# Overlapping the final residual stage with the last chunks: a second landing pair in the weight staging buffer, the last two outputs finished on VectorE, and an earlier sum-of-squares matmul

A Trainium2 kernel in raw Bass, reviewed for correctness before it was run.

## The reference

~~~python
import numpy as np
import jax
import jax.numpy as jnp
def _softmax(x, axis=-1):
    return jax.nn.softmax(x, axis=axis)
def _gelu(x):
    return jax.nn.gelu(x, approximate=True)
def _silu(x):
    return jax.nn.silu(x)
def _sigmoid(x):
    return jax.nn.sigmoid(x)
def _layernorm(x, axis=-1, eps=1e-05):
    m = jnp.mean(x, axis=axis, keepdims=True)
    v = jnp.var(x, axis=axis, keepdims=True)
    return (x - m) / jnp.sqrt(v + eps)
def _scatter_add(tgt, idx, src, axis=0):
    return tgt.at[idx].add(src)
def _segment_sum(src, seg, n):
    return jax.ops.segment_sum(src, seg, n)
kernel_name = 'mk_recurrent_d1_jaxref_r8_78caa7'
def setup_inputs(seed: int=0):
    np.random.seed(seed)
    _w = jnp.asarray
    def _L0_attn_setup():
        import jax, jax.numpy as jnp
        import numpy as np
        from jax import lax
        H = 64
        P = 64
        N = 128
        G = 8
        K = 4
        D_MODEL = 512
        I = H * P
        GN = G * N
        CONV_DIM = I + 2 * GN
        PROJ = I + CONV_DIM + H
        EPS = 1e-05
        GROUP_SIZE = I // G
        def _reference_tuple_inner(hidden_states, in_proj_w, conv_weight, conv_bias, dt_bias, A_log, D, norm_weight, out_proj_w):
            B, L, _ = hidden_states.shape
            proj = jnp.einsum('bld,pd->blp', hidden_states, in_proj_w)
            gate = proj[..., :I]
            hbc = proj[..., I:I + CONV_DIM]
            dt = proj[..., -H:]
            pad = jnp.pad(hbc, ((0, 0), (K - 1, 0), (0, 0)))
            conv = conv_bias
            for k in range(K):
                conv = conv + pad[:, k:k + L, :] * conv_weight[:, k]
            xBC = jax.nn.silu(conv)
            x = xBC[..., :I].reshape(B, L, H, P)
            Bm = xBC[..., I:I + GN].reshape(B, L, G, N)
            Cm = xBC[..., I + GN:].reshape(B, L, G, N)
            hpg = H // G
            B_h = jnp.repeat(Bm, hpg, axis=2)
            C_h = jnp.repeat(Cm, hpg, axis=2)
            dt_p = jax.nn.softplus(dt + dt_bias)
            A = -jnp.exp(A_log)
            dA = jnp.exp(dt_p * A)
            dtx = dt_p[..., None] * x
            def step(state, inp):
                dA_t, dtx_t, B_t, C_t = inp
                state = state * dA_t[..., None, None] + dtx_t[..., None] * B_t[:, :, None, :]
                y_t = jnp.einsum('bhpn,bhn->bhp', state, C_t)
                return (state, y_t)
            xs = (jnp.moveaxis(dA, 1, 0), jnp.moveaxis(dtx, 1, 0), jnp.moveaxis(B_h, 1, 0), jnp.moveaxis(C_h, 1, 0))
            state0 = jnp.zeros((B, H, P, N), jnp.float32)
            final_state, ys = lax.scan(step, state0, xs)
            y = jnp.moveaxis(ys, 0, 1) + x * D[None, None, :, None]
            y = y.reshape(B, L, I)
            yg = y.reshape(B, L, G, GROUP_SIZE)
            var = jnp.mean(yg * yg, axis=-1, keepdims=True)
            yn = (yg * lax.rsqrt(var + EPS)).reshape(B, L, I) * norm_weight
            yn = yn * jax.nn.silu(gate)
            out = jnp.einsum('bli,di->bld', yn, out_proj_w)
            conv_state_new = jnp.moveaxis(hbc[:, L - (K - 1):, :], 1, 2)
            return (out, conv_state_new, final_state)
        key = jax.random.key(seed)
        ks = jax.random.split(key, 6)
        B, L = (2, 256)
        s = 0.02
        return {'hidden_states': jax.random.normal(ks[0], (B, L, D_MODEL), jnp.float32), 'in_proj_w': jax.random.normal(ks[1], (PROJ, D_MODEL), jnp.float32) * s, 'conv_weight': jax.random.normal(ks[2], (CONV_DIM, K), jnp.float32) * s, 'conv_bias': jnp.zeros((CONV_DIM,), jnp.float32), 'dt_bias': jnp.ones((H,), jnp.float32), 'A_log': jnp.log(jnp.arange(1, H + 1, dtype=jnp.float32)), 'D': jnp.ones((H,), jnp.float32), 'norm_weight': jnp.ones((I,), jnp.float32), 'out_proj_w': jax.random.normal(ks[3], (D_MODEL, I), jnp.float32) * s}
    _L0_attn_in = _L0_attn_setup()
    def _L0_ffn_setup():
        import jax, jax.numpy as jnp
        import numpy as np
        B_, S, D_IN, D_OUT = (4, 256, 512, 512)
        N, RANK, ALPHA = (8, 16, 32)
        SCALE = ALPHA / RANK
        key = jax.random.key(seed)
        kx, ka, kb, kw, kbias = jax.random.split(key, 5)
        x = jax.random.normal(kx, (B_, S, D_IN), dtype=jnp.float32)
        lora_A = jax.random.normal(ka, (N, RANK, D_IN), dtype=jnp.float32) * (1.0 / np.sqrt(D_IN))
        lora_B = jax.random.normal(kb, (N, D_OUT, RANK), dtype=jnp.float32) * (1.0 / np.sqrt(RANK))
        W = jax.random.normal(kw, (D_OUT, D_IN), dtype=jnp.float32) * (1.0 / np.sqrt(D_IN))
        bias = jax.random.normal(kbias, (D_OUT,), dtype=jnp.float32) * 0.01
        lora_weights = jnp.full((N,), 1.0 / N, dtype=jnp.float32)
        return {'x': x, 'lora_A': lora_A, 'lora_B': lora_B, 'W': W, 'bias': bias, 'lora_weights': lora_weights}
    _L0_ffn_in = _L0_ffn_setup()
    _d = {'L0_attn_hidden_states': _L0_attn_in['hidden_states'], 'L0_attn_in_proj_w': _L0_attn_in['in_proj_w'], 'L0_attn_conv_weight': _L0_attn_in['conv_weight'], 'L0_attn_conv_bias': _L0_attn_in['conv_bias'], 'L0_attn_dt_bias': _L0_attn_in['dt_bias'], 'L0_attn_A_log': _L0_attn_in['A_log'], 'L0_attn_D': _L0_attn_in['D'], 'L0_attn_norm_weight': _L0_attn_in['norm_weight'], 'L0_attn_out_proj_w': _L0_attn_in['out_proj_w'], 'L0_ffn_lora_A': _L0_ffn_in['lora_A'], 'L0_ffn_lora_B': _L0_ffn_in['lora_B'], 'L0_ffn_W': _L0_ffn_in['W'], 'L0_ffn_bias': _L0_ffn_in['bias'], 'L0_ffn_lora_weights': _L0_ffn_in['lora_weights']}
    _x0 = _d['L0_attn_hidden_states']
    _d['L0_attn_hidden_states'] = jax.random.normal(jax.random.fold_in(jax.random.key(seed), 1), (2, 1024, 512), dtype=_x0.dtype)
    del _x0
    return _d
def reference(L0_attn_hidden_states, L0_attn_in_proj_w, L0_attn_conv_weight, L0_attn_conv_bias, L0_attn_dt_bias, L0_attn_A_log, L0_attn_D, L0_attn_norm_weight, L0_attn_out_proj_w, L0_ffn_lora_A, L0_ffn_lora_B, L0_ffn_W, L0_ffn_bias, L0_ffn_lora_weights):
    def _L0_attn_ref(hidden_states, in_proj_w, conv_weight, conv_bias, dt_bias, A_log, D, norm_weight, out_proj_w):
        import jax, jax.numpy as jnp
        import numpy as np
        from jax import lax
        H = 64
        P = 64
        N = 128
        G = 8
        K = 4
        D_MODEL = 512
        I = H * P
        GN = G * N
        CONV_DIM = I + 2 * GN
        PROJ = I + CONV_DIM + H
        EPS = 1e-05
        GROUP_SIZE = I // G
        def _reference_tuple_inner(hidden_states, in_proj_w, conv_weight, conv_bias, dt_bias, A_log, D, norm_weight, out_proj_w):
            B, L, _ = hidden_states.shape
            proj = jnp.einsum('bld,pd->blp', hidden_states, in_proj_w)
            gate = proj[..., :I]
            hbc = proj[..., I:I + CONV_DIM]
            dt = proj[..., -H:]
            pad = jnp.pad(hbc, ((0, 0), (K - 1, 0), (0, 0)))
            conv = conv_bias
            for k in range(K):
                conv = conv + pad[:, k:k + L, :] * conv_weight[:, k]
            xBC = jax.nn.silu(conv)
            x = xBC[..., :I].reshape(B, L, H, P)
            Bm = xBC[..., I:I + GN].reshape(B, L, G, N)
            Cm = xBC[..., I + GN:].reshape(B, L, G, N)
            hpg = H // G
            B_h = jnp.repeat(Bm, hpg, axis=2)
            C_h = jnp.repeat(Cm, hpg, axis=2)
            dt_p = jax.nn.softplus(dt + dt_bias)
            A = -jnp.exp(A_log)
            dA = jnp.exp(dt_p * A)
            dtx = dt_p[..., None] * x
            def step(state, inp):
                dA_t, dtx_t, B_t, C_t = inp
                state = state * dA_t[..., None, None] + dtx_t[..., None] * B_t[:, :, None, :]
                y_t = jnp.einsum('bhpn,bhn->bhp', state, C_t)
                return (state, y_t)
            xs = (jnp.moveaxis(dA, 1, 0), jnp.moveaxis(dtx, 1, 0), jnp.moveaxis(B_h, 1, 0), jnp.moveaxis(C_h, 1, 0))
            state0 = jnp.zeros((B, H, P, N), jnp.float32)
            final_state, ys = lax.scan(step, state0, xs)
            y = jnp.moveaxis(ys, 0, 1) + x * D[None, None, :, None]
            y = y.reshape(B, L, I)
            yg = y.reshape(B, L, G, GROUP_SIZE)
            var = jnp.mean(yg * yg, axis=-1, keepdims=True)
            yn = (yg * lax.rsqrt(var + EPS)).reshape(B, L, I) * norm_weight
            yn = yn * jax.nn.silu(gate)
            out = jnp.einsum('bli,di->bld', yn, out_proj_w)
            conv_state_new = jnp.moveaxis(hbc[:, L - (K - 1):, :], 1, 2)
            return (out, conv_state_new, final_state)
        return _reference_tuple_inner(hidden_states, in_proj_w, conv_weight, conv_bias, dt_bias, A_log, D, norm_weight, out_proj_w)[0]
    def _L0_ffn_ref(x, lora_A, lora_B, W, bias, lora_weights):
        import jax, jax.numpy as jnp
        import numpy as np
        B_, S, D_IN, D_OUT = (4, 256, 512, 512)
        N, RANK, ALPHA = (8, 16, 32)
        SCALE = ALPHA / RANK
        h = jnp.einsum('bsd,nrd->nbsr', x, lora_A)
        coef = (SCALE * lora_weights)[:, None, None]
        lora_out = jnp.einsum('nbsr,nor->bso', h, lora_B * coef)
        base = jnp.einsum('bsd,od->bso', x, W) + bias
        return base + lora_out
    x = L0_attn_hidden_states
    xn = _layernorm(x, axis=-1)
    s = _L0_attn_ref(xn, L0_attn_in_proj_w, L0_attn_conv_weight, L0_attn_conv_bias, L0_attn_dt_bias, L0_attn_A_log, L0_attn_D, L0_attn_norm_weight, L0_attn_out_proj_w)
    g = _silu(_L0_ffn_ref(xn, L0_ffn_lora_A, L0_ffn_lora_B, L0_ffn_W, L0_ffn_bias, L0_ffn_lora_weights))
    x = x + s * g
    return x
_drawn_inputs = setup_inputs
def setup_inputs(seed=0):
    import zlib
    import numpy as np
    out = dict(_drawn_inputs(seed))
    spreads = {'L0_attn_conv_bias': (0.0, 0.1),
     'L0_attn_dt_bias': (1.0, 0.6),
     'L0_attn_D': (1.0, 0.2),
     'L0_attn_norm_weight': (1.0, 0.2),
     'L0_ffn_lora_weights': (0.125, 0.2)}
    factors = {'L0_attn_A_log': 64.0, 'L0_ffn_bias': 24.674}
    for name, (base, spread) in spreads.items():
        noise = np.random.default_rng([zlib.crc32(name.encode()), seed]).standard_normal(out[name].shape)
        drawn = base * np.exp(spread * noise) if base else spread * noise
        out[name] = jnp.asarray(drawn.astype(out[name].dtype))
    for name, factor in factors.items():
        out[name] = (out[name] * factor).astype(out[name].dtype)
    return out
~~~

## The kernel before

This version passed the check below.

Parts that the change does not touch are left out, as marked.

~~~python
from contextlib import ExitStack
import concourse.bass as bass
from concourse import mybir
F32 = mybir.dt.float32
F32R = mybir.dt.float32r
ALU = mybir.AluOpType
ACT = mybir.ActivationFunctionType
P = 128
BATCH, SEQ, DM = 2, 1024, 512
HEADS, HD, NS, GROUPS, TAPS = 64, 64, 128, 8, 4
INNER = HEADS * HD
GC = INNER // GROUPS
GH = HEADS // GROUPS
CONV = INNER + 2 * GROUPS * NS
KT = DM // P
XT = GC // P
MT = XT + 2
BLK = 512
NCH = SEQ // P
CPB = BLK // P
NBLK = SEQ // BLK
LORA_N, LORA_R = 8, 16
LORA_SCALE = 32 / 16
EPS = 1e-5
A_LOG_MAX = 88.7
EXP_ZERO = -200.0
NB = GROUPS * NBLK * BATCH
N = NB * CPB
TOK = BATCH * NCH
LAG = 4
DRAIN = 2
STEPS = TOK + LAG
TURN = N // 2 - NCH + 1
# ... lines 34 to 60 left out
    nb, r = i // CPB + 1, i % CPB
    return nb * MT + 2 * r if r < CPB - 1 and nb < NB else None
def taps_done(k):
    return (TAPS - 1) * (k + 1)
def tile_of(k):
    nb, at = divmod(k, MT)
    m = tile_order(nb)[at]
    g, blk = nb // NBLK % GROUPS, nb % NBLK
    return nb, m, blk, g * MT + m
def finished(i):
    u = i - DRAIN
    return u // (NCH * GROUPS) * NCH + u % NCH if u >= 0 and group(u) % GROUPS == GROUPS - 1 else None
def heads_bc(ap, n=HD):
    return ap.unsqueeze(2).to_broadcast([P, GH, n])
def by_head(ap):
    return ap.rearrange("p (h c) -> p h c", h=GH)
def build(nc, hidden, w_in_t, conv_w, conv_b, dt_bias, a_log, d_skip, norm_w, w_out_t,
          lora_a, lora_b_t, w_ffn_t, ffn_bias, lora_w, out):
    ctx = ExitStack()
    with ctx:
        def sb(name, shape, dt=F32):
            return ctx.enter_context(nc.sbuf_tensor(name, shape, dt))
        def sem(name):
            return ctx.enter_context(nc.semaphore("s_" + name))
        decays_d = nc.dram_tensor("decays_d", [BATCH, NCH, HEADS, P], F32).ap()
        totals_d = nc.dram_tensor("totals_d", [BATCH, NCH, HEADS], F32).ap()
        prefix_d = nc.dram_tensor("prefix_d", [P, NCH, P], F32).ap()
        rows_d = nc.dram_tensor("rows_d", [BATCH, NCH, HEADS, P], F32).ap()
        ffn_d = nc.dram_tensor("ffn_d", [BATCH, NCH, P, DM], F32).ap()
        xn_d = nc.dram_tensor("xn_d", [2, NCH, P, KT, P], F32).ap()
# ... lines 91 to 138 left out
        def bank(name):
            return ctx.enter_context(nc.psum_tensor(name, [P, 512], F32))
# ... lines 141 to 144 left out
        S = {name: sem(name) for name in """
            lora_par par eye loraw lora_b stat mv var half rstd norm turn_x hi lo
            wffn landed_ffn landed_dt mm_ffn ffn_wl ffn_wh ffn_lo biased ffn_act ffn_st0 ffn_st1
            nega mm_dt z absz e u negc lnu ru cru dt da dexp zero ecopy estart dstart pfx mm_pt pt
            st_decays10 st_decays11 st_decays00 st_decays01 st_totals10 st_totals11 st_totals00 st_totals01
            st_prefix0 st_prefix1 landed_totals0 landed_totals1
            landed_stage0 landed_stage1 scaled hi_dt lo_dt hi_cx lo_cx hi_cbc lo_cbc hi_gate lo_gate
            hi_out lo_out
            mm_conv tap0 tail edge_in edge_sum taps silu
            landed_decay0 landed_decay1 landed_decay2
            landed_rows0 landed_rows1 st_rows10 st_rows11 st_rows00 st_rows01
            mm_t dtx scan last xw mm_bt b_tok mm_g M skip cpre mm_gate sgate mm_in mm_u
            y state sdec square sum1 sum2 mm_ssq var2 rstd2 yg hi2 lo2 mm_out osum
            landed_io st_xn0 st_xn1 st_xn2 st_xn3 landed_xn0 landed_xn1 fin1 fin2 stored
            """.split()}
        landed_x = [sem(f"landed_x{c}") for c in range(NCH)]
        landed_prefix = [sem(f"landed_prefix{c}") for c in range(NCH)]
        landed_stage = [S["landed_stage0"], S["landed_stage1"]]
        landed_decay = [S["landed_decay0"], S["landed_decay1"], S["landed_decay2"]]
        ffn_st = [S["ffn_st0"], S["ffn_st1"]]
        st_xn = [S["st_xn0"], S["st_xn1"], S["st_xn2"], S["st_xn3"]]
        landed_xn = [S["landed_xn0"], S["landed_xn1"]]
        st_prefix = [S["st_prefix0"], S["st_prefix1"]]
        landed_totals = [S["landed_totals0"], S["landed_totals1"]]
        st_decays = {(1, 0): S["st_decays10"], (1, 1): S["st_decays11"], (0, 0): S["st_decays00"],
                     (0, 1): S["st_decays01"]}
# ... lines 171 to 178 left out
        dt_raw = room[:, KT * DM:KT * (DM + P)].rearrange("p (t c) -> p t c", t=KT)
        def in_cols(a, n):
            return w_in_t[:, a:a + n].rearrange("(t p) c -> p t c", p=P)
        def staged(at, cols):
            return stage[at][:, 0:KT * cols].rearrange("p (t c) -> p t c", t=KT)
        def token(t):
            return 1 - t // NCH, t % NCH
        ffn_out = [sgate[:, i, :, :].rearrange("p t i -> p (t i)") for i in range(2)]
        def gate_slot(k):
            return sgate[:, k % CPB, :, :] if k // CPB % 2 == 0 else sgate[:, :, k % CPB, :]
        def gate_of(m):
            return sgate[:, :, m % CPB, :] if m // CPB % 2 == 0 else sgate[:, m % CPB, :, :]
        def turns(ps):
            return ps[:, :].rearrange("p (t c) -> p t c", t=KT)
        def chunk_cols(c):
            return slice(c * P, (c + 1) * P)
        def block_cols(c):
            return chunk_cols(c % CPB)
        RATES = [(1, 0), (1, 1), (0, 0), (0, 1)]
        def rate_rooms(q):
            b, j = RATES[q]
            if j == 0:
                return [decay[1][:, 0:BLK], decay[1][:, BLK:], decay[2][:, 0:BLK], decay[2][:, BLK:]]
            if b == 0:
                return [out_sum[:, c, :] for c in range(CPB, NCH)]
# ... lines 204 to 212 left out
        def _(e):
            w = Waits(e)
            def norm_fetch(t):
                b, c = token(t)
                if t >= NCH:
                    w.wait_ge(S["turn_x"], t - NCH + 1)
                e.dma_start(out_sum[:, c, :], hidden[b, c * P:(c + 1) * P, :]).then_inc(landed_x[c], 16)
            def rate_store(q):
                b, j = RATES[q]
# ... lines 222 to 261 left out
            def fetch_gate(g):
                if g == 0:
                    w.wait_ge(S["hi_cx"], KT)
                    w.wait_ge(S["lo_cx"], KT)
                else:
                    w.wait_ge(S["hi_out"], XT * g)
                    w.wait_ge(S["lo_out"], XT * g)
                e.dma_start(staged(0, GC), in_cols(g % GROUPS * GC, GC)).then_inc(landed_stage[0], 16)
            def fetch_out(g):
                w.wait_ge(S["hi_gate"], XT * (g + 1))
# ... lines 272 to 308 left out
                w.wait_ge(S["sdec"], decayed(i - 2))
                w.wait_ge(st_prefix[c // CPB], 16)
                e.dma_start(prefix_dt[:, c, :], prefix_d[:, c, :]).then_inc(landed_prefix[c], 16)
                w.wait_ge(st_totals[1, c // CPB], 16)
                e.dma_start(total_bc[:, c * HEADS:(c + 1) * HEADS],
                            totals_d[1, c].partition_broadcast(P)).then_inc(landed_prefix[c], 16)
            def fetch_last(f):
                b, c = f // NCH, f % NCH
                if f == 0:
                    w.wait_ge(S["mm_pt"], 2)
                    w.wait_ge(S["dstart"], 2)
                    w.wait_ge(st_decays[1, 1], 16)
                else:
                    w.wait_ge(S["fin2"], f)
                w.wait_ge(ffn_st[0], 16 * NCH)
                w.wait_ge(ffn_st[1], 16 * NCH)
                e.dma_start(io[:, :], ffn_d[b, c]).then_inc(S["landed_io"], 16)
                e.dma_start(x_again[:, :], hidden[b, c * P:(c + 1) * P, :]).then_inc(S["landed_io"], 16)
            def store(f):
                b, c = f // NCH, f % NCH
                w.wait_ge(S["fin2"], f + 1)
                e.dma_start(out[b, c * P:(c + 1) * P, :], out_sum[:, c, :]).then_inc(S["stored"], 16)
            norm_fetch(0)
            norm_fetch(1)
            for dst, src in ((lora_a_sb, lora_a), (lora_b_sb, lora_b_t), (bias_sb, ffn_bias.partition_broadcast(P))):
                e.dma_start(dst, src).then_inc(S["wffn"], 16)
            e.dma_start(ffn_raw, w_ffn_t.rearrange("(t p) c -> p t c", p=P)).then_inc(S["landed_ffn"], 16)
            for i in range(2):
                e.dma_start(dt_raw[:, :, i * HEADS:(i + 1) * HEADS],
                            in_cols(INNER + CONV, HEADS)).then_inc(S["landed_dt"], 16)
            for t in range(2, NCH):
                norm_fetch(t)
            fetch_conv_x(0)
            fetch_conv_bc(0)
            for s in range(STEPS):
                if 1 <= s <= NCH:
                    norm_fetch(s - 1 + NCH)
                if s >= LAG:
                    t = s - LAG
                    b, c = token(t)
                    w.wait_ge(S["ffn_act"], t + 1)
                    e.dma_start(ffn_d[b, c], ffn_out[t % 2]).then_inc(ffn_st[c % 2], 16)
                if 4 <= s < NCH + 4:
                    keep_normed(s - 4)
# ... lines 353 to 360 left out
            for i in range(N + DRAIN):
# ... lines 362 to 365 left out
                    fetch_decays(i + 1)
                if i == 2:
                    rate(3, 4)
                if i == 3:
                    rate(3, 5)
                if 0 <= i - TURN < NCH:
                    reload_prefix(i)
                    blk, r = divmod(i - TURN, CPB)
                    for c in ((0, 1), (2,), (3,), ())[r]:
                        fetch_normed(blk * CPB + c)
                if i + 1 < N and (i + 1) % NCH:
                    fetch_rows(i + 1)
                if i > 0 and finished(i - 1) is not None:
                    store(finished(i - 1))
                if f is not None:
                    fetch_last(f)
                if i < N and left:
                    if at == 2:
                        fetch_gate(g + 1)
                    if at == 3:
                        fetch_conv_bc(g + 1)
                    if at == 5 and left > 1:
                        fetch_conv_x(g + 2)
                    if at == 6:
                        fetch_out(g + 1)
            store(TOK - 1)
            w.wait_ge(S["stored"], 16 * TOK)
            for b, j in RATES:
                w.wait_ge(st_decays[b, j], 16)
# ... lines 395 to 400 left out
        def _(e):
# ... lines 402 to 405 left out
            def split_gate(g, tiles):
                w.wait_ge(landed_stage[0], 32 + 32 * g)
                if g == 0:
                    w.wait_ge(S["mm_ffn"], KT + TOK)
                for t in tiles:
                    w.wait_ge(S["mm_gate"], NCH * g - CPB + t + 1 if g > 0 else 0)
# ... lines 412 to 605 left out
        def _(e):
# ... lines 607 to 640 left out
            def rate(q, part):
# ... lines 642 to 654 left out
                elif part == 3:
                    w.wait_ge(S["ru"], q + 1)
                    e.tensor_tensor(es, es, us, ALU.mult).then_inc(S["cru"], 1)
                    w.wait_ge(S["cru"], q + 1)
                    w.wait_ge(S["lnu"], q + 1)
                    e.tensor_tensor(ds, ds, es, ALU.subtract).then_inc(S["dt"], 1)
                    w.wait_ge(S["dt"], 2 * q + 1)
                    e.scalar_tensor_tensor(ds, zs, 0.0, ds, ALU.max, ALU.add).then_inc(S["dt"], 1)
                    w.wait_ge(S["dt"], 2 * q + 2)
                    w.wait_ge(S["nega"], 3)
                    e.tensor_scalar(us, ds, nega_sb[:, 0:1], EXP_ZERO, ALU.mult, ALU.max).then_inc(S["da"], 1)
                elif part == 4:
                    e.memset(zs, 0.0).then_inc(S["zero"], 1)
# ... lines 668 to 675 left out
                    e.tensor_tensor_scan(ds[heads, :], es[heads, :], zs[heads, :], 0.0, ALU.mult,
                                         ALU.add).then_inc(S["pfx"], 1)
            for s in range(STEPS):
                if s < TOK:
# ... lines 680 to 682 left out
                if s == 1:
                    w.wait_ge(S["lora_par"], 16)
                    e.tensor_scalar(loraw_sb[:, :], loraw_sb[:, :], LORA_SCALE, None, ALU.mult).then_inc(S["loraw"], 1)
                    w.wait_ge(S["wffn"], 48)
                    w.wait_ge(S["loraw"], 1)
                    e.tensor_scalar(lora_bs_sb, lora_b_sb, loraw_sb[:, 0:1], None, ALU.mult).then_inc(S["lora_b"], 1)
                    w.wait_ge(S["landed_ffn"], 16)
                    for t in range(KT):
                        w.wait_ge(S["mm_ffn"], t + 1)
                        e.tensor_tensor(ffn_raw[:, t, :], ffn_raw[:, t, :], ps_conv[t % 2][:, :],
                                        ALU.add).then_inc(S["ffn_wl"], 1)
                if s == 3:
                    w.wait_ge(S["par"], 128)
                    e.tensor_scalar(nega_sb[:, :], nega_sb[:, :], A_LOG_MAX, None, ALU.min).then_inc(S["nega"], 1)
                    w.wait_ge(S["nega"], 2)
                    e.tensor_scalar(nega_sb[:, :], nega_sb[:, :], -1.0, None, ALU.mult).then_inc(S["nega"], 1)
                if 2 <= s <= TOK + 1:
                    norm_lo(s - 2)
                if s >= LAG:
                    t = s - LAG
                    w.wait_ge(S["mm_ffn"], KT + t + 1)
                    w.wait_ge(S["ffn_act"], t)
                    e.tensor_tensor(skip[:, :], (ps_y if t % 2 == 0 else ps_gate)[:, :], bias_sb,
                                    ALU.add).then_inc(S["biased"], 1)
                for q, n in rate_part(s):
                    if q < 3:
                        rate(q, part_of(q, n))
                if s > 14:
                    taps(s - 15)
            taps(MT - 1)
            for i in range(N + DRAIN):
                m, u = i - 1, i - DRAIN
                cm = m % NCH
                if 0 <= m < N and conv_late(m) is not None:
                    taps(conv_late(m))
                if i < N:
                    b, c, g = batch(i), i % NCH, group(i) % GROUPS
                    dx, d = dtx[i % 2], decay[i % 3]
                    step_size = prefix_dt[:, c, HEADS + g * GH:HEADS + (g + 1) * GH]
                    w.wait_ge(S["mm_t"], i + 1)
                    if b == 0:
                        w.wait_ge(S["pt"], 3 + c // CPB)
                        w.wait_ge(landed_totals[c // CPB], 16)
# ... lines 726 to 728 left out
                    e.tensor_tensor(by_head(dx[:, :]), by_head(turned_x[:, :]), heads_bc(step_size),
                                    ALU.mult).then_inc(S["dtx"], 1)
                    w.wait_ge(landed_decay[i % 3], 16 * (i // 3 + 1))
                    w.wait_ge(S["eye"], 2)
                    e.tensor_tensor_scan(d[:, :], d[:, :], eye8[:, :, :].rearrange("p h i -> p (h i)"), 0.0,
                                         ALU.mult, ALU.add).then_inc(S["scan"], 1)
                    if c < NCH - 1:
                        w.wait_ge(S["scan"], i + 1)
                        w.wait_ge(S["xw"], inner(i) - 1)
                        e.tensor_tensor(last[:, :, :], by_head(d[:, :])[:, :, P - 1:P], step_size.unsqueeze(2),
                                        ALU.mult).then_inc(S["last"], 1)
                        w.wait_ge(S["last"], inner(i))
                        w.wait_ge(S["mm_u"], inner(i) - 1)
                        e.tensor_tensor(by_head(xw[:, :]), by_head(turned_x[:, :]),
                                        last[:, :, :].to_broadcast([P, GH, HD]), ALU.mult).then_inc(S["xw"], 1)
                if 0 <= m < N:
                    w.wait_ge(S["mm_in"], m + 1)
                    w.wait_ge(S["skip"], m + 1)
                    e.tensor_tensor(ps_y[:, :], ps_y[:, :], skip[:, :], ALU.add).then_inc(S["y"], 1)
                if 0 <= m < N and cm < NCH - 1:
                    new = state[(group(m) + cm) % 2]
                    w.wait_ge(S["mm_u"], inner(m))
                    w.wait_ge(S["sdec"], decayed(m - 1) if m > 0 else 0)
                    if cm > 0:
                        e.tensor_tensor(new[:, :], ps_s[:, :], new[:, :], ALU.add).then_inc(S["state"], 1)
                    else:
                        w.wait_ge(S["mm_in"], m - 1)
                        e.tensor_copy(new[:, :], ps_s[:, :]).then_inc(S["state"], 1)
                if i == 0:
                    rate(3, 1)
                if i == 2:
                    rate(3, 4)
                if 0 <= m < N:
                    w.wait_ge(S["square"], m + 1)
                    w.wait_ge(S["sgate"], m // CPB * CPB + CPB)
                    e.tensor_tensor(turns(ps_y), turns(ps_y), gate_of(m), ALU.mult).then_inc(S["yg"], 1)
                if u >= 0:
                    acc, scale = out_sum[:, u % NCH, :], rstd_col[:, u % 2:u % 2 + 1]
                    w.wait_ge(S["mm_out"], u + 1)
                    w.wait_ge(S["rstd2"], u + 1)
                    if group(u) % GROUPS == 0:
                        if batch(u) > 0:
                            w.wait_ge(S["stored"], 16 * (u % NCH + 1))
                        e.tensor_scalar(acc, ps_out[:, :], scale, None, ALU.mult).then_inc(S["osum"], 1)
                    else:
                        w.wait_ge(S["osum"], u - NCH + 1)
                        e.scalar_tensor_tensor(acc, ps_out[:, :], scale, acc, ALU.mult, ALU.add).then_inc(S["osum"], 1)
                if 0 <= m < N:
                    w.wait_ge(S["hi2"], m + 1)
                    w.wait_ge(S["mm_out"], m)
                    e.tensor_tensor(ynt_lo[:, :, :], turns(ps_y), ynt_hi[:, :, :].bitcast(F32),
                                    ALU.subtract).then_inc(S["lo2"], 1)
                if i < N and conv_early(i) is not None:
                    taps(conv_early(i))
                if i < N:
                    w.wait_ge(S["scan"], i + 1)
                    w.wait_ge(S["mm_g"], i + 1)
                    w.wait_ge(S["last"], inner(i))
                    e.tensor_tensor(by_head(d[:, :]), by_head(d[:, :]),
                                    ps_g[:, P:2 * P].unsqueeze(1).to_broadcast([P, GH, P]),
                                    ALU.mult).then_inc(S["M"], 1)
                if i in (0, 1):
                    rate(3, (2, 3)[i])
        @block.gpsimd
        def _(e):
# ... lines 794 to 803 left out
            def split_conv_x(g, tiles):
                for t in tiles:
                    w.wait_ge(S["hi_cx"], KT * g + t + 1)
                    split_lo(wconv_lo[:, :, 0:GC], staged(0 if g == 0 else 1, GC), wconv_hi[:, :, 0:GC], [t], S["lo_cx"])
            def split_conv_bc(g, tiles):
                for t in tiles:
                    w.wait_ge(S["hi_cbc"], KT * g + t + 1)
                    split_lo(wconv_lo[:, :, GC:], staged(1, 2 * NS), wconv_hi[:, :, GC:], [t], S["lo_cbc"])
            def split_out(g, tiles):
# ... lines 813 to 815 left out
            def edges(g):
# ... lines 817 to 820 left out
                for d in range(TAPS - 1, 0, -1):
                    w.wait_ge(S["edge_sum"], (TAPS - 1) * g + TAPS - 1 - d)
                    e.tensor_tensor(edge_in[:, :, 0:d], tails[:, :, TAPS - 1 - d:],
                                    convw_sb[:, tiles, TAPS - 1 - d:TAPS - d].to_broadcast([P, MT, d]),
                                    ALU.mult).then_inc(S["edge_in"], 1)
                    w.wait_ge(S["edge_in"], (TAPS - 1) * g + TAPS - d)
                    before = convb_sb[:, tiles, :].to_broadcast([P, MT, d]) if d == TAPS - 1 else edge[:, :, 0:d]
                    e.tensor_tensor(edge[:, :, 0:d], edge_in[:, :, 0:d], before,
                                    ALU.add).then_inc(S["edge_sum"], 1)
            def norm_rstd(t):
                c = token(t)[1]
                w.wait_ge(S["var"], t + 1)
                w.wait_ge(S["half"], 1)
                e.tensor_tensor(rstd[:, c:c + 1], rstd[:, c:c + 1], half[:, :], ALU.pow).then_inc(S["rstd"], 1)
            def fin_multiply(f):
                b, c = f // NCH, f % NCH
                acc = out_sum[:, c, :]
                w.wait_ge(S["osum"], (b * GROUPS + GROUPS - 1) * NCH + c + 1)
                w.wait_ge(S["landed_io"], 32 * (f + 1))
                e.tensor_tensor(acc, acc, io[:, :], ALU.mult).then_inc(S["fin1"], 1)
            def fin_add(f):
                b, c = f // NCH, f % NCH
                acc = out_sum[:, c, :]
                w.wait_ge(S["fin1"], f + 1)
                e.tensor_tensor(acc, acc, x_again[:, :], ALU.add).then_inc(S["fin2"], 1)
            e.memset(eye8[:, :, :], 0.0).then_inc(S["eye"], 1)
            w.wait_ge(S["eye"], 1)
            e.affine_select(out=eye8[:, :, :], in_=eye8[:, :, :], compare_op=ALU.not_equal, fill=1.0, base=0,
                            pattern=[[0, GH], [-1, P]], channel_multiplier=1).then_inc(S["eye"], 1)
            e.memset(ones[:, :], 1.0).then_inc(S["eye"], 1)
            e.memset(half[:, :], -0.5).then_inc(S["half"], 1)
            e.memset(eps[:, :], EPS).then_inc(S["half"], 1)
            for s in range(STEPS):
                if s < TOK:
                    norm_rstd(s)
                if s == 1:
                    for t in range(KT):
# ... lines 858 to 869 left out
            for i in range(N + DRAIN):
                m, u = i - 1, i - DRAIN
                f = finished(i)
                if u >= 0:
                    col = slice(u % 2, u % 2 + 1)
                    w.wait_ge(S["var2"], u + 1)
                    w.wait_ge(S["osum"], u - 1)
                    e.tensor_tensor(rstd_col[:, col], mean_square[:, col], half[:, :], ALU.pow).then_inc(S["rstd2"], 1)
                if i < N:
                    g, at = divmod(i, NCH)
# ... lines 880 to 890 left out
                if i < N and i % NCH > 0:
# ... lines 892 to 894 left out
                    e.tensor_tensor(cpre[k % 2][:, :, :], cpre[k % 2][:, :, :],
                                    xc[i // CPB % 2][:, XT + 1, block_cols(i % NCH)].unsqueeze(1).to_broadcast(
                                        [P, GH, P]), ALU.mult).then_inc(S["cpre"], 1)
                if 0 <= m < N:
                    bm, cm, gm = batch(m), m % NCH, group(m) % GROUPS
                    w.wait_ge(S["square"], m + 1)
                    e.tensor_tensor(square[:, 0:2 * P], square[:, 0:2 * P], square[:, 2 * P:], ALU.add).then_inc(S["sum1"], 1)
                    w.wait_ge(S["sum1"], m + 1)
                    w.wait_ge(S["mm_ssq"], m)
                    e.tensor_tensor(square_sum[:, :], square[:, 0:P], square[:, P:2 * P], ALU.add).then_inc(S["sum2"], 1)
                    if cm < NCH - 2:
                        new, dec = state[(group(m) + cm) % 2], state[(group(m) + cm + 1) % 2]
# ... lines 907 to 915 left out
                        e.tensor_tensor(by_head(dec[:, :]), by_head(new[:, :]), heads_bc(total_bc[:, first:first + GH]),
                                        ALU.mult).then_inc(S["sdec"], 1)
                if i < N:
                    nb, gi = i // CPB, group(i) % GROUPS
                    w.wait_ge(S["silu"], max(conv_no(nb, t) for t in range(XT)) + 1)
                    w.wait_ge(S["par"], 128)
                    w.wait_ge(S["y"], i)
                    w.wait_ge(S["ffn_act"], TOK)
                    e.tensor_tensor(turns(skip), xc[nb % 2][:, 0:XT, block_cols(i % NCH)],
                                    dskip_sb[:, gi * XT:(gi + 1) * XT].unsqueeze(2).to_broadcast([P, XT, P]),
                                    ALU.mult).then_inc(S["skip"], 1)
                if i < N and i % NCH == 0:
                    edges(group(i))
                if f is not None:
                    fin_multiply(f)
                    fin_add(f)
        @block.tensor
        def _(e):
            w = Waits(e)
            def passes(ps, a, b, n, second, third, done):
                (a_hi, a_lo), (b_hi_, b_lo_) = a, b
                for t in range(n):
                    e.matmul(ps, a_hi(t), b_hi_(t), start=t == 0, stop=False)
                second()
                for t in range(n):
                    e.matmul(ps, a_lo(t), b_hi_(t), start=False, stop=False)
                third()
                for t in range(n - 1):
                    e.matmul(ps, a_hi(t), b_lo_(t), start=False, stop=False)
                e.matmul(ps, a_hi(n - 1), b_lo_(n - 1), start=False, stop=True).then_inc(done, 1)
            def xn_cols(cols):
                return lambda t: xn_hi[:, t, cols], lambda t: xn_lo[:, t, cols]
            def weights(hi, lo, cols):
                return lambda t: hi[:, t, cols], lambda t: lo[:, t, cols]
            def turn_x(t):
                b, c = token(t)
                src, ps = out_sum[:, c, :], turned[t % 2]
                w.wait_ge(S["norm"], t + 1)
                w.wait_ge(S["eye"], 2)
                w.wait_ge(S["lo"], t - 1)
                for k in range(KT - 1):
                    e.transpose(ps[:, k * P:(k + 1) * P], src[:, k * P:(k + 1) * P], eye)
                e.transpose(ps[:, (KT - 1) * P:], src[:, (KT - 1) * P:], eye).then_inc(S["turn_x"], 1)
            def conv(k):
                nb, m, blk, tile = tile_of(k)
                g = nb // NBLK
                ready = NCH + (blk + 1) * CPB
                if m < XT:
                    w.wait_ge(S["hi_cx"], KT * (g + 1))
                else:
                    w.wait_ge(S["hi_cbc"], KT * (g + 1))
                w.wait_ge(S["hi"], ready)
                if nb >= NB // 2:
                    w.wait_ge(landed_xn[blk], 32 * CPB)
                def w_lo_ready():
                    w.wait_ge(S["lo_cx"] if m < XT else S["lo_cbc"], KT * (g + 1))
                def xn_lo_ready():
                    w.wait_ge(S["lo"], ready)
# ... lines 974 to 976 left out
            def rate(q, part):
# ... lines 978 to 986 left out
                elif part == 5:
# ... lines 988 to 992 left out
                    for i in range(CPB - 1):
                        e.transpose(ps_s[:, i * P:(i + 1) * P], ds[:, i * P:(i + 1) * P], eye)
                    e.transpose(ps_s[:, (CPB - 1) * P:], ds[:, (CPB - 1) * P:], eye).then_inc(S["mm_pt"], 1)
            for s in range(STEPS):
                if 1 <= s <= TOK:
                    turn_x(s - 1)
                if s == 1:
                    w.wait_ge(S["lora_b"], 1)
                    w.wait_ge(S["wffn"], 48)
                    for t in range(KT):
                        w.wait_ge(S["ffn_wl"], t - 1)
                        e.matmul(ps_conv[t % 2][:, :], lora_a_sb[:, t * P:(t + 1) * P], lora_bs_sb, start=True,
                                 stop=True).then_inc(S["mm_ffn"], 1)
                if 3 <= s < 3 + TOK:
                    t = s - 3
# ... lines 1008 to 1011 left out
                    passes((ps_y if t % 2 == 0 else ps_gate)[:, :], xn_cols(chunk_cols(c)),
                           weights(wgate_hi, wgate_lo, slice(0, GC)), KT,
                           lambda: w.wait_ge(S["lo"], t + 1), lambda: w.wait_ge(S["ffn_lo"], KT), S["mm_ffn"])
                for q, n in rate_part(s):
                    if q < 3 or n == 0:
# ... lines 1017 to 1020 left out
            def turn_xc(i):
                nb = i // CPB
                w.wait_ge(S["lo"], TOK - 1)
                w.wait_ge(S["dtx"], i)
                w.wait_ge(S["xw"], inner(i - 1) if i > 0 else 0)
# ... lines 1026 to 1029 left out
            def gate(k):
                t, blk, group_no = k % XT, k // XT % NBLK, k // NCH
                w.wait_ge(S["biased"], TOK)
                w.wait_ge(S["sgate"], k)
                w.wait_ge(S["hi_gate"], XT * group_no + t + 1)
                w.wait_ge(S["hi"], TOK)
                w.wait_ge(S["lo"], TOK)
                if k >= N // 2:
                    w.wait_ge(landed_xn[blk], 32 * CPB)
                passes(ps_gate[:, :], weights(wgate_hi, wgate_lo, chunk_cols(t)),
                       xn_cols(slice(blk * BLK, (blk + 1) * BLK)), KT,
                       lambda: w.wait_ge(S["lo_gate"], XT * group_no + t + 1), lambda: None, S["mm_gate"])
            turn_xc(0)
            for i in range(N + DRAIN):
                m, u = i - 1, i - DRAIN
                xb, cc = xc[i // CPB % 2], block_cols(i % NCH)
                cm, gm = m % NCH, group(m)
                if u >= 0:
                    gu = group(u)
                    w.wait_ge(S["z"], len(RATES))
                    w.wait_ge(S["osum"], u)
                    w.wait_ge(S["hi2"], u + 1)
                    w.wait_ge(S["hi_out"], XT * (gu + 1))
                    passes(ps_out[:, :], (lambda t: ynt_hi[:, t, :], lambda t: ynt_lo[:, t, :]),
                           weights(wout_hi, wout_lo, slice(0, DM)), XT,
                           lambda: w.wait_ge(S["lo2"], u + 1), lambda: w.wait_ge(S["lo_out"], XT * (gu + 1)),
                           S["mm_out"])
                if 0 <= m < N:
                    mx, dx = decay[m % 3], dtx[m % 2]
                    w.wait_ge(S["M"], m + 1)
                    w.wait_ge(S["biased"], TOK)
                    w.wait_ge(S["dtx"], m + 1)
                    w.wait_ge(S["lo2"], m)
                    if cm > 0:
                        w.wait_ge(S["state"], inner(m - 1))
                        w.wait_ge(S["cpre"], later(m))
                        before, c_left = state[(gm + cm - 1) % 2], cpre[(later(m) - 1) % 2]
                    for two in range(0, GH, 2):
                        for h in (two, two + 1):
                            y_h = ps_y[h % 2 * HD:(h % 2 + 1) * HD, h // 2 * P:(h // 2 + 1) * P]
                            mixed = e.matmul(y_h, dx[:, h * HD:(h + 1) * HD], mx[:, h * P:(h + 1) * P], start=True,
                                             stop=cm == 0, skip_group_check=True)
                        if cm > 0:
                            for h in (two, two + 1):
                                y_h = ps_y[h % 2 * HD:(h % 2 + 1) * HD, h // 2 * P:(h // 2 + 1) * P]
                                mixed = e.matmul(y_h, before[:, h * HD:(h + 1) * HD], c_left[:, h, :], start=False,
                                                 stop=True, skip_group_check=True)
                    mixed.then_inc(S["mm_in"], 1)
                if u >= 0:
                    w.wait_ge(S["eye"], 3)
                    w.wait_ge(S["sum2"], u + 1)
                    w.wait_ge(S["M"], min(i, N))
                    e.matmul(ps_g[:, 2 * P:2 * P + 1], square_sum[:, :], ones[:, :], start=True, stop=True,
                             skip_group_check=True).then_inc(S["mm_ssq"], 1)
                if i < N and i % NCH < NCH - 1:
                    w.wait_ge(S["silu"], conv_no(i // CPB, XT) + 1)
                    w.wait_ge(S["M"], i)
                    w.wait_ge(S["var2"], u if u >= 0 else 0)
                    w.wait_ge(S["lo"], TOK)
                    e.transpose(ps_g[:, 0:P], xb[:, XT, cc], eye).then_inc(S["mm_bt"], 1)
                if i < N and conv_early(i) is not None:
                    conv(conv_early(i))
                for k in gated(i):
                    gate(k)
                if i == 3:
                    rate(3, 5)
                if i < N and i % NCH < NCH - 1:
# ... lines 1097 to 1099 left out
                    w.wait_ge(S["state"], inner(m) if m >= 0 else 0)
                    e.matmul(ps_s[:, :], b_tok[:, :], xw[:, :], start=True, stop=True).then_inc(S["mm_u"], 1)
                if i < N and conv_late(i) is not None:
                    conv(conv_late(i))
                if i + 1 < N:
                    turn_xc(i + 1)
                if i < N:
# ... lines 1107 to 1110 left out
                    e.matmul(ps_g[:, P:2 * P], xb[:, XT, cc], xb[:, XT + 1, cc], start=True, stop=True,
                             skip_group_check=True).then_inc(S["mm_g"], 1)
def kernel(L0_attn_hidden_states, L0_attn_in_proj_w, L0_attn_conv_weight, L0_attn_conv_bias, L0_attn_dt_bias,
           L0_attn_A_log, L0_attn_D, L0_attn_norm_weight, L0_attn_out_proj_w, L0_ffn_lora_A, L0_ffn_lora_B,
# ... lines 1115 to 1139 left out
    args = [nc.dram_tensor(name, a.shape, mybir.dt.from_np(a.dtype), kind="ExternalInput").ap()
            for name, a in arrays.items()]
    out = nc.dram_tensor("out", (BATCH, SEQ, DM), F32, kind="ExternalOutput").ap()
# ... lines 1143 to 1146 left out
~~~

## The change

The change shortens the tail of the kernel, where each finished chunk becomes `out_sum * ffn + hidden`. Odd chunks of the second batch land in `stage[1]`, which is idle once all convolution weights are split, so fetches alternate between two room pairs and run ahead of the stores. The last two chunks are finished on the vector engine. The very last one folds its seven earlier groups and the residual first, then adds the last group as `ps_out * scale * factor`. The last sum-of-squares matmul moves inside the output projection, so the final `rstd2` is ready sooner.

~~~diff
--- before.py
+++ after.py
@@ -69,8 +69,12 @@
     return nb, m, blk, g * MT + m
 def finished(i):
     u = i - DRAIN
     return u // (NCH * GROUPS) * NCH + u % NCH if u >= 0 and group(u) % GROUPS == GROUPS - 1 else None
+def apart(f):
+    return f >= NCH and f % 2 == 1
+def landings(f):
+    return sum(apart(k) == apart(f) for k in range(f + 1))
 def heads_bc(ap, n=HD):
     return ap.unsqueeze(2).to_broadcast([P, GH, n])
 def by_head(ap):
     return ap.rearrange("p (h c) -> p h c", h=GH)
@@ -154,9 +158,9 @@
             landed_decay0 landed_decay1 landed_decay2
             landed_rows0 landed_rows1 st_rows10 st_rows11 st_rows00 st_rows01
             mm_t dtx scan last xw mm_bt b_tok mm_g M skip cpre mm_gate sgate mm_in mm_u
             y state sdec square sum1 sum2 mm_ssq var2 rstd2 yg hi2 lo2 mm_out osum
-            landed_io st_xn0 st_xn1 st_xn2 st_xn3 landed_xn0 landed_xn1 fin1 fin2 stored
+            landed_io landed_io_apart st_xn0 st_xn1 st_xn2 st_xn3 landed_xn0 landed_xn1 fin1 fin2 last_out stored
             """.split()}
         landed_x = [sem(f"landed_x{c}") for c in range(NCH)]
         landed_prefix = [sem(f"landed_prefix{c}") for c in range(NCH)]
         landed_stage = [S["landed_stage0"], S["landed_stage1"]]
@@ -187,8 +191,12 @@
         def gate_slot(k):
             return sgate[:, k % CPB, :, :] if k // CPB % 2 == 0 else sgate[:, :, k % CPB, :]
         def gate_of(m):
             return sgate[:, :, m % CPB, :] if m // CPB % 2 == 0 else sgate[:, m % CPB, :, :]
+        def last_rooms(f):
+            if apart(f):
+                return stage[1][:, 0:DM], stage[1][:, DM:2 * DM], S["landed_io_apart"]
+            return io[:, :], x_again[:, :], S["landed_io"]
         def turns(ps):
             return ps[:, :].rearrange("p (t c) -> p t c", t=KT)
         def chunk_cols(c):
             return slice(c * P, (c + 1) * P)
@@ -317,17 +325,25 @@
                 if f == 0:
                     w.wait_ge(S["mm_pt"], 2)
                     w.wait_ge(S["dstart"], 2)
                     w.wait_ge(st_decays[1, 1], 16)
+                elif apart(f):
+                    w.wait_ge(S["hi_cx"], KT * BATCH * GROUPS)
+                    w.wait_ge(S["lo_cx"], KT * BATCH * GROUPS)
+                    w.wait_ge(S["hi_cbc"], KT * BATCH * GROUPS)
+                    w.wait_ge(S["lo_cbc"], KT * BATCH * GROUPS)
+                    w.wait_ge(S["fin2"], f - 1 if f > NCH + 1 else 0)
                 else:
-                    w.wait_ge(S["fin2"], f)
+                    w.wait_ge(S["fin2"], f - 1 if f > NCH else f)
                 w.wait_ge(ffn_st[0], 16 * NCH)
                 w.wait_ge(ffn_st[1], 16 * NCH)
-                e.dma_start(io[:, :], ffn_d[b, c]).then_inc(S["landed_io"], 16)
-                e.dma_start(x_again[:, :], hidden[b, c * P:(c + 1) * P, :]).then_inc(S["landed_io"], 16)
+                factor, addend, landed = last_rooms(f)
+                e.dma_start(factor, ffn_d[b, c]).then_inc(landed, 16)
+                e.dma_start(addend, hidden[b, c * P:(c + 1) * P, :]).then_inc(landed, 16)
             def store(f):
                 b, c = f // NCH, f % NCH
                 w.wait_ge(S["fin2"], f + 1)
+                w.wait_ge(S["osum"], N if f == TOK - 1 else 0)
                 e.dma_start(out[b, c * P:(c + 1) * P, :], out_sum[:, c, :]).then_inc(S["stored"], 16)
             norm_fetch(0)
             norm_fetch(1)
             for dst, src in ((lora_a_sb, lora_a), (lora_b_sb, lora_b_t), (bias_sb, ffn_bias.partition_broadcast(P))):
@@ -374,11 +390,13 @@
                     for c in ((0, 1), (2,), (3,), ())[r]:
                         fetch_normed(blk * CPB + c)
                 if i + 1 < N and (i + 1) % NCH:
                     fetch_rows(i + 1)
+                if f is not None and f > NCH:
+                    fetch_last(f)
                 if i > 0 and finished(i - 1) is not None:
                     store(finished(i - 1))
-                if f is not None:
+                if f is not None and f <= NCH:
                     fetch_last(f)
                 if i < N and left:
                     if at == 2:
                         fetch_gate(g + 1)
@@ -709,8 +727,17 @@
                         rate(q, part_of(q, n))
                 if s > 14:
                     taps(s - 15)
             taps(MT - 1)
+            def fin(f, sums):
+                acc = out_sum[:, f % NCH, :]
+                factor, addend, landed = last_rooms(f)
+                w.wait_ge(S["osum"], sums)
+                w.wait_ge(landed, 32 * landings(f))
+                e.tensor_tensor(acc, acc, factor, ALU.mult).then_inc(S["fin1"], 1)
+                w.wait_ge(S["fin1"], f + 1)
+                w.wait_ge(S["fin2"], f)
+                e.tensor_tensor(acc, acc, addend, ALU.add).then_inc(S["fin2"], 1)
             for i in range(N + DRAIN):
                 m, u = i - 1, i - DRAIN
                 cm = m % NCH
                 if 0 <= m < N and conv_late(m) is not None:
@@ -763,22 +790,35 @@
                     w.wait_ge(S["sgate"], m // CPB * CPB + CPB)
                     e.tensor_tensor(turns(ps_y), turns(ps_y), gate_of(m), ALU.mult).then_inc(S["yg"], 1)
                 if u >= 0:
                     acc, scale = out_sum[:, u % NCH, :], rstd_col[:, u % 2:u % 2 + 1]
-                    w.wait_ge(S["mm_out"], u + 1)
-                    w.wait_ge(S["rstd2"], u + 1)
+                    if u < N - 1:
+                        w.wait_ge(S["mm_out"], u + 1)
+                        w.wait_ge(S["rstd2"], u + 1)
                     if group(u) % GROUPS == 0:
                         if batch(u) > 0:
                             w.wait_ge(S["stored"], 16 * (u % NCH + 1))
                         e.tensor_scalar(acc, ps_out[:, :], scale, None, ALU.mult).then_inc(S["osum"], 1)
+                    elif u == N - 1:
+                        factor = last_rooms(TOK - 1)[0]
+                        fin(TOK - 1, u - NCH + 1)
+                        w.wait_ge(S["mm_out"], u + 1)
+                        w.wait_ge(S["rstd2"], u + 1)
+                        e.scalar_tensor_tensor(factor, ps_out[:, :], scale, factor, ALU.mult,
+                                               ALU.mult).then_inc(S["last_out"], 1)
+                        w.wait_ge(S["last_out"], 1)
+                        w.wait_ge(S["fin2"], TOK)
+                        e.tensor_tensor(acc, acc, factor, ALU.add).then_inc(S["osum"], 1)
                     else:
                         w.wait_ge(S["osum"], u - NCH + 1)
                         e.scalar_tensor_tensor(acc, ps_out[:, :], scale, acc, ALU.mult, ALU.add).then_inc(S["osum"], 1)
                 if 0 <= m < N:
                     w.wait_ge(S["hi2"], m + 1)
                     w.wait_ge(S["mm_out"], m)
                     e.tensor_tensor(ynt_lo[:, :, :], turns(ps_y), ynt_hi[:, :, :].bitcast(F32),
                                     ALU.subtract).then_inc(S["lo2"], 1)
+                if u == N - 2:
+                    fin(TOK - 2, u + 1)
                 if i < N and conv_early(i) is not None:
                     taps(conv_early(i))
                 if i < N:
                     w.wait_ge(S["scan"], i + 1)
@@ -834,16 +874,17 @@
                 e.tensor_tensor(rstd[:, c:c + 1], rstd[:, c:c + 1], half[:, :], ALU.pow).then_inc(S["rstd"], 1)
             def fin_multiply(f):
                 b, c = f // NCH, f % NCH
                 acc = out_sum[:, c, :]
+                factor, _, landed = last_rooms(f)
                 w.wait_ge(S["osum"], (b * GROUPS + GROUPS - 1) * NCH + c + 1)
-                w.wait_ge(S["landed_io"], 32 * (f + 1))
-                e.tensor_tensor(acc, acc, io[:, :], ALU.mult).then_inc(S["fin1"], 1)
+                w.wait_ge(landed, 32 * landings(f))
+                e.tensor_tensor(acc, acc, factor, ALU.mult).then_inc(S["fin1"], 1)
             def fin_add(f):
                 b, c = f // NCH, f % NCH
                 acc = out_sum[:, c, :]
                 w.wait_ge(S["fin1"], f + 1)
-                e.tensor_tensor(acc, acc, x_again[:, :], ALU.add).then_inc(S["fin2"], 1)
+                e.tensor_tensor(acc, acc, last_rooms(f)[1], ALU.add).then_inc(S["fin2"], 1)
             e.memset(eye8[:, :, :], 0.0).then_inc(S["eye"], 1)
             w.wait_ge(S["eye"], 1)
             e.affine_select(out=eye8[:, :, :], in_=eye8[:, :, :], compare_op=ALU.not_equal, fill=1.0, base=0,
                             pattern=[[0, GH], [-1, P]], channel_multiplier=1).then_inc(S["eye"], 1)
@@ -925,9 +966,9 @@
                                     dskip_sb[:, gi * XT:(gi + 1) * XT].unsqueeze(2).to_broadcast([P, XT, P]),
                                     ALU.mult).then_inc(S["skip"], 1)
                 if i < N and i % NCH == 0:
                     edges(group(i))
-                if f is not None:
+                if f is not None and f < TOK - 2:
                     fin_multiply(f)
                     fin_add(f)
         @block.tensor
         def _(e):
@@ -1038,8 +1079,18 @@
                     w.wait_ge(landed_xn[blk], 32 * CPB)
                 passes(ps_gate[:, :], weights(wgate_hi, wgate_lo, chunk_cols(t)),
                        xn_cols(slice(blk * BLK, (blk + 1) * BLK)), KT,
                        lambda: w.wait_ge(S["lo_gate"], XT * group_no + t + 1), lambda: None, S["mm_gate"])
+            def sum_squares(u):
+                w.wait_ge(S["eye"], 3)
+                w.wait_ge(S["sum2"], u + 1)
+                w.wait_ge(S["M"], min(u + DRAIN, N))
+                e.matmul(ps_g[:, 2 * P:2 * P + 1], square_sum[:, :], ones[:, :], start=True, stop=True,
+                         skip_group_check=True).then_inc(S["mm_ssq"], 1)
+            def yn_lo_ready(u):
+                if u == N - 1:
+                    sum_squares(u)
+                w.wait_ge(S["lo2"], u + 1)
             turn_xc(0)
             for i in range(N + DRAIN):
                 m, u = i - 1, i - DRAIN
                 xb, cc = xc[i // CPB % 2], block_cols(i % NCH)
@@ -1050,11 +1101,10 @@
                     w.wait_ge(S["osum"], u)
                     w.wait_ge(S["hi2"], u + 1)
                     w.wait_ge(S["hi_out"], XT * (gu + 1))
                     passes(ps_out[:, :], (lambda t: ynt_hi[:, t, :], lambda t: ynt_lo[:, t, :]),
-                           weights(wout_hi, wout_lo, slice(0, DM)), XT,
-                           lambda: w.wait_ge(S["lo2"], u + 1), lambda: w.wait_ge(S["lo_out"], XT * (gu + 1)),
-                           S["mm_out"])
+                           weights(wout_hi, wout_lo, slice(0, DM)), XT, lambda: yn_lo_ready(u),
+                           lambda: w.wait_ge(S["lo_out"], XT * (gu + 1)), S["mm_out"])
                 if 0 <= m < N:
                     mx, dx = decay[m % 3], dtx[m % 2]
                     w.wait_ge(S["M"], m + 1)
                     w.wait_ge(S["biased"], TOK)
@@ -1074,14 +1124,10 @@
                                 y_h = ps_y[h % 2 * HD:(h % 2 + 1) * HD, h // 2 * P:(h // 2 + 1) * P]
                                 mixed = e.matmul(y_h, before[:, h * HD:(h + 1) * HD], c_left[:, h, :], start=False,
                                                  stop=True, skip_group_check=True)
                     mixed.then_inc(S["mm_in"], 1)
-                if u >= 0:
-                    w.wait_ge(S["eye"], 3)
-                    w.wait_ge(S["sum2"], u + 1)
-                    w.wait_ge(S["M"], min(i, N))
-                    e.matmul(ps_g[:, 2 * P:2 * P + 1], square_sum[:, :], ones[:, :], start=True, stop=True,
-                             skip_group_check=True).then_inc(S["mm_ssq"], 1)
+                if 0 <= u < N - 1:
+                    sum_squares(u)
                 if i < N and i % NCH < NCH - 1:
                     w.wait_ge(S["silu"], conv_no(i // CPB, XT) + 1)
                     w.wait_ge(S["M"], i)
                     w.wait_ge(S["var2"], u if u >= 0 else 0)
~~~

## The check

The check is the build for the chip, then a run in the instruction-level simulator with its race detector on. The run must end, and the outputs must be finite and agree with the reference within bounds. The ways it can end:

A. it passes
B. a data race: two accesses to the same memory (SBUF, PSUM or DRAM) that nothing orders, a PSUM bank conflict among them
C. a semaphore race: a wait that different increments can meet, or an increment or clear that is not ordered with a wait and can change what the wait sees
D. deadlock or hang: instructions wait on each other for ever, whether the build finds the cycle, the simulator stops, or the run times out
E. NaN or inf turns up in an output or on the way
F. wrong values: finite, but they differ from the reference by more than the check allows
G. a read of memory that was never written or still holds another tile's data, or an access out of bounds
H. the build refuses the kernel: no space, an operand or instruction that the hardware rules do not allow, or a check of the builder such as low-precision accumulation
I. the chip stops the program with an error

## The review, before the run

Constants: N=128, TOK=16, NCH=8, DRAIN=2. `finished(i)` gives f=8..15 at i=122..129. `apart` holds for f=9, 11, 13, 15.

**`stage[1]` as a landing room.** Its earlier users are the conv weight splits, with `hi` and `lo` counts of KT per group over 16 groups, so 64 each. `fetch_last(9)` waits for 64 on `hi_cx`, `lo_cx`, `hi_cbc` and `lo_cbc`. The last convs wait for the same 64 before i=123, so the wait is reachable and covers both readers. `staged(1, GC)` needs 2048 columns, so `[DM:2*DM]` is in bounds. The `landed_stage[0]` count (32 + 32g) places gate and out weights in stage 0, away from this buffer.

**Reuse of the two pairs.**
- f=10, 12, 14 wait for `fin2` ≥ 9, 11, 13, which means chunks 8, 10, 12 have been read from `io` and `x_again`.
- f=11, 13, 15 wait for 10, 12, 14, which means chunks 9, 11, 13 are done with `stage[1]`.
- f=8 still waits for 8.

**Landing counts.** `landed_io` receives f=0..8, 10, 12, 14: 12 pairs, 384 = 32·`landings(14)`. `landed_io_apart` receives 4 pairs, 128 = 32·`landings(15)`. Each fetch follows consumption of the previous one on its own semaphore, so transfers of two chunks cannot mix in one wait.

**`fin1` and `fin2`, now raised by two engines.** This deserves the least trust. GpSimd's `fin_add(13)` waits for `fin1` ≥ 14, and vector's multiply of chunk 14 also raises `fin1`. Fetch 14 needs only `fin2` ≥ 13, so the landing does not order the two.

The ordering comes from elsewhere. `fin(TOK - 2, u + 1)` waits for `osum` ≥ 127. That sum waited for `rstd2` ≥ 127, because u=126 still satisfies `if u < N - 1`. GpSimd issues the 127th `rstd2` at i=128, after its i=127 wait on `fin1` ≥ 14. Vector's increment therefore cannot satisfy GpSimd's wait. For `fin2`, vector explicitly waits `w.wait_ge(S["fin2"], f)` before its add.

**Last chunk.** `fin(15, 120)` uses groups 0..6 of `out_sum[:, 7]`. It gives S·g + x, and then `factor` becomes ps_out·scale·g and is added. That equals (S + s)·g + x.
- The overwrite of `factor` follows the multiply that read it, through `fin1` ≥ 16.
- The final add waits for `last_out` and `fin2` ≥ 16. The Trainium skill page on VectorE says a same-engine read-after-write needs a semaphore; each such pair here has one.
- `store(15)` waits for `fin2` ≥ 16 and `osum` ≥ 128, so it cannot take the half-finished value.
- `mm_out` and `rstd2` ≥ 128 are waited for before `ps_out` and `scale` are read.

**Moved sum of squares.** At u=127 the matmul sits between passes of an open `ps_out` group. It writes `ps_g`, a different bank. The Trainium skill page on PSUM limits the clearing of written-bits to the output's own bank, so the partial sum survives. The previous column value was read before `var2` = 127, which precedes `rstd2` 127, then `osum` 127, and passes(127) waits for that. `M` ≥ 128 covers vector's read of the bank. For u<127, `min(u + DRAIN, N)` equals the old `min(i, N)`.

**Deadlock.**
- sum2(127) needs `square` 128 and `mm_ssq` 127, both from work at i=128; neither needs passes(127).
- lo2(127) is issued before `fin(14)`, so the projection does not wait for the residual fetch.
- Sync reaches fetch 14 after `fin2` 13 and fetch 15 after `store(13)` at `fin2` 14. Both counts come from GpSimd at i ≤ 127.
- GpSimd skips f ≥ 14, so each chunk is finished exactly once.

**Build.** `scalar_tensor_tensor` takes one PSUM input, as before. The visible semaphores total about 143, below the 256 on the core, of which some are reserved. All operands are fp32 over 128 partitions, as far as the visible code shows. The declaration of `stage` is hidden, but its existing use takes plain fp32 weight DMAs.

**Numerics.** Only the association of the last sum changes.

A 88%, B 3%, C 3%, D 2%, E 0.5%, F 1.5%, G 0.5%, H 1%, I 0.5%.

Forecast: A

## The result

The version passed the check. It also gave the right result on a Trainium2 chip.

## Which parts matter

Each of these was run through the same check:

- the change without its part at lines 1042 to 1083 (from `turn_xc(0)`) of the kernel before: passed the check

## Why

The check passed with its race detector on, so it found no new overlap that nothing orders. The riskiest places follow. No slip named below was run.

**Two engines on `fin1` and `fin2`.**
- GpSimd finishes chunks 0 to 13 and VectorE finishes 14 and 15. `fin_add(13)` waits for `fin1` ≥ 14, so an early VectorE increment could have met that wait.
- It cannot come early. `fin(TOK - 2, u + 1)` waits for `osum` ≥ 127. That sum waited for `rstd2` ≥ 127, because u = 126 still takes `if u < N - 1`.
- GpSimd issues the 127th `rstd2` in trip i = 128, after its `fin1` wait for chunk 13 in trip 127.
- `fin2` is ordered directly: `w.wait_ge(S["fin2"], f)` stands before VectorE's add.
- Testing `u < N - 2` would remove the `rstd2` wait on which the first ordering rests. The `osum` wait in `fin` guards its read of `out_sum`; VectorE's program order already puts its multiply after that `rstd2` wait.

**Rooms in flight.**
- Chunks 9, 11, 13 and 15 land in `stage[1]`, the rest of batch 1 in `io` and `x_again`. Fetches 10 to 15 each wait for `fin2` ≥ f − 1, so the chunk two earlier, which used the same pair, has been added.
- Fetch 9 waits for 64 on `hi_cx`, `lo_cx`, `hi_cbc` and `lo_cbc`, the full totals of 4 × 16 splits.
- `landed_io` ends at 384 after 12 pairs and `landed_io_apart` at 128 after 4. These match `32 * landings(f)` for f = 14 and f = 15.
- One shared semaphore would have been a hazard, since fetches f and f + 1 can now be in flight together. The Trainium skill's DMA page says that the increments of two such transfers can together meet the wait meant for the first.

**The last chunk.**
- `fin(TOK - 1, u - NCH + 1)` waits for `osum` ≥ 120, the sum that closed group 6 of chunk 7. It forms S·g + x.
- `factor` then becomes `ps_out` · scale · g and is added, which equals (S + s)·g + x.
- `fin2` reaches 16 before that last add. `w.wait_ge(S["osum"], N if f == TOK - 1 else 0)` keeps the store from reading the unfinished value. Without it, the store and the final add would touch `out_sum` with nothing between them.
- The overwrite of `factor` follows `fin1` ≥ 16, and the final add follows `last_out` and `fin2` ≥ 16.

**The moved sum of squares.**
- For u = 127 the matmul runs inside the open `ps_out` group but writes `ps_g`, another bank, so the partial sum is kept.
- `sum2` ≥ 128 needs `square` 128 and `mm_ssq` 127. The latter comes from `sum_squares(126)` in trip 128, before the projection of trip 129, so there is no cycle.
- `if 0 <= u < N - 1` keeps it from being issued twice.
- With the changes at lines 1042 to 1083 left out, the check also passed. The old place therefore passes too, and the rest of the change does not need the move in order to pass.

**What stays open.** No timings are shown, so the gain is not settled. The reader of the sum-of-squares column and the declaration of `stage` are in lines left out; the passing run covers them, but the printed text does not.

## On a chip

A simulator pass by itself leaves open whether real engine and DMA timing exposes an ordering that the simulator did not model. Here the version also gave the right result on a Trainium2 chip, as stated with the result. Whether the tail became shorter there rests on nothing shown.

## The review in hindsight

The forecast was right. The deciding step was following `fin1` past the place where the order is not visible. The review noted that "the landing does not order the two", then found the order through `osum` ≥ 127, `rstd2` ≥ 127 and GpSimd's program order from trip 127 to trip 128.

The `fin2` waits of the fetches settled the reused rooms, and the totals of 384 and 128 settled the waits on the two landing semaphores. The `osum` wait in `store` settled the half-finished last chunk.

The review judged the moved matmul safe, and the kernel passes with the move and without it. One step leans on text that is not printed: that `var2` marks the end of the read of the sum-of-squares column. It turned out no fault.

## What to carry to other kernels

When a second engine begins to increment a semaphore, take every wait on it and ask whether the new increment can arrive before the old one; the order may come through a chain of other semaphores, so follow it to a program-order step. When fetches start to run ahead, give each room its own landing semaphore and recount its total against the last wait. When the final write is moved after the increment that the store waits on, check that the store also waits for the new last write.
